# A change to a kernel

A Trainium2 kernel in raw Bass. Each change is traced through the code before it is run; then its result is given, and at the end why.

## The inputs

The reference program's inputs, by name, type and shape:

~~~text
L0_attn_a_x: float32 [8, 256, 128]
L0_attn_a_Wq: float32 [128, 128]
L0_attn_a_Wk: float32 [128, 128]
L0_attn_a_Wv: float32 [128, 128]
L0_attn_a_Wo: float32 [128, 128]
L0_attn_b_w_qkv: float32 [128, 3072]
L0_attn_b_w_out: float32 [1024, 128]
L0_ffn_gate_w: float32 [8, 128]
L0_ffn_gate_b: float32 [8]
L0_ffn_w1: float32 [8, 256, 128]
L0_ffn_b1: float32 [8, 256]
L0_ffn_w3: float32 [8, 256, 128]
L0_ffn_b3: float32 [8, 256]
L0_ffn_w2: float32 [8, 128, 128]
L0_ffn_b2: float32 [8, 128]
L0_ffn_sw1: float32 [256, 128]
L0_ffn_sb1: float32 [256]
L0_ffn_sw3: float32 [256, 128]
L0_ffn_sb3: float32 [256]
L0_ffn_sw2: float32 [128, 128]
L0_ffn_sb2: float32 [128]
L1_attn_a_W_Q: float32 [128, 128]
L1_attn_a_W_K: float32 [128, 128]
L1_attn_a_W_V: float32 [128, 128]
L1_attn_a_W_O: float32 [128, 128]
L1_attn_b_W_up: float32 [128, 256]
L1_attn_b_b_up: float32 [256]
L1_attn_b_conv_w: float32 [128, 3]
L1_attn_b_conv_b: float32 [128]
L1_attn_b_W_delta: float32 [128, 128]
L1_attn_b_b_delta: float32 [128]
L1_attn_b_W_B: float32 [128, 64]
L1_attn_b_b_B: float32 [64]
L1_attn_b_W_C: float32 [128, 64]
L1_attn_b_b_C: float32 [64]
L1_attn_b_A_log: float32 [128, 64]
L1_attn_b_D_skip: float32 [128]
L1_attn_b_W_down: float32 [128, 128]
L1_attn_b_b_down: float32 [128]
L1_ffn_gate_w: float32 [32, 128]
L1_ffn_w_gate_up: float32 [32, 128, 128]
L1_ffn_w_down: float32 [32, 64, 128]
L1_ffn_shared_w_gate_up: float32 [128, 128]
L1_ffn_shared_w_down: float32 [64, 128]
~~~

## The kernel

This version passes the check below. Parts that the changes do not touch are left out, as marked.

~~~python
from contextlib import ExitStack
import concourse.bass as bass
from concourse import mybir
LAYERS = 8
PASSES = 4
ALU = mybir.AluOpType
ACT = mybir.ActivationFunctionType
AX_X = mybir.AxisListType.X
F32 = mybir.dt.float32
BF16 = mybir.dt.bfloat16
F32R = mybir.dt.float32r
P = 128
T = 512
NT = T // P
L = 256
NB = T // L
H = 16
DA = 8
DB = 64
E0, K0 = 8, 2
E1, K1 = 32, 4
CAP = 128
ALPHA, LIMIT = 1.702, 7.0
WARM = {"first": 4, "features": 10, "parts": 24, "residual": 3}
BIG = 1e30
def layout(parts):
    at, where = 0, {}
    for name, width in parts:
        where[name] = (at, width)
        at += width
    return where, at
def tables():
    const = layout([("mean", P), ("centre", P), ("ident", P), ("eps", 1), ("cosq", L), ("sinq", L),
                    ("cosk", L), ("sink", L), ("keep", T), ("heads", P), ("hot", 2 * P), ("rows", 4),
                    ("seg0", NT * E0), ("seg1", NT * E1)])
    half = layout([("pick", 16 * P), ("lower", P), ("ones", P), ("hide", P),
                   ("identb", P)])
    groups = [
        layout([("wq", P), ("wk", P)] + [(f"{w}{e}", P) for w in ("wv", "wo") for e in range(DA)]),
        layout([("gate", E0), ("gate_b", E0), ("b1g", 9), ("b1l", 9), ("b3g", 9), ("b3l", 9), ("b2", P)]
# ... lines 41 to 47 stand in the diff
                ("skip", P), ("b_down", 1), ("a_log", 64)]),
    ]
    return const, half, groups
def up_tables():
    return [layout([(f"{w}{e}", P) for e in range(E0 + 1) for w in ("w1g", "w3g", "w1l", "w3l")]),
            layout([(f"{w}{p}", P) for p in range(E1 // 2) for w in ("g", "u")])]
class Core:
    def __init__(self, nc, ctx, const_in, half_in, weights_in, up_in):
        self.nc, self.ctx = nc, ctx
        self.const_in, self.half_in, self.weights_in, self.up_in = const_in, half_in, weights_in, up_in
        self.const_at, self.half_at, self.group_at = tables()
        sb = self.sb
        self.const = sb("const", [P, self.const_at[1]])
        self.half = sb("half", [P, self.half_at[1]], BF16)
        self.weights = {g: sb(f"weights{g}", [P, self.group_at[g][1]]) for g in (3, 4, 5)}
        self.up_at = up_tables()
        self.up_high, self.up_low, self.up_whole = {}, {}, {}
        self.x = sb("x_resid", [P, PASSES, T])
        self.xn = sb("x_norm", [P, 2, T])
        self.sq = sb("x_square", [P, T])
        self.xc = sb("x_centred", [P, T])
        self.a_neg = sb("a_neg", [P, 64])
        self.base = sb("base", [P, 2, E1])
        self.banks = ctx.enter_context(nc.psum_tensor("banks", [P, 8, 512], F32))
        self.bank = [self.banks[:, i, :] for i in range(8)]
        self.tokens = [ctx.enter_context(nc.semaphore(f"tokens{p}")) for p in range(PASSES)]
# ... lines 74 to 82 left out
    def sb(self, name, shape, dt=F32):
        return self.ctx.enter_context(self.nc.sbuf_tensor(name, shape, dt, side="left"))
    def hold_weights(self, ctx, groups):
        for g in groups:
            self.weights[g] = ctx.enter_context(
                self.nc.sbuf_tensor(f"weights{g}", [P, self.group_at[g][1]], F32, side="left"))
# ... lines 89 to 92 left out
    def hold_whole(self, ctx, n, side):
        self.up_whole[n] = ctx.enter_context(
            self.nc.sbuf_tensor(f"up_whole{n}", [P, self.up_at[n][1]], F32, side=side))
    def room(self, number):
        home, side = ExitStack(), ("right", "left")[number % 2]
        def sb(name, shape, dt=F32):
            return home.enter_context(self.nc.sbuf_tensor(f"{name}_{number}", shape, dt, side=side))
# ... lines 100 to 118 left out
    def w(self, g, name):
        at, width = self.group_at[g][0][name]
        return self.weights[g][:, at:at + width]
    def up_parts(self, n, name):
        at, width = self.up_at[n][0][name]
        return self.up_high[n][:, at:at + width], self.up_low[n][:, at:at + width]
    def semaphores(self, layer, names):
        self.generations.pop(0).close()
        self.generations.append(self.ctx.enter_context(ExitStack()))
        self.opened += 1
        return {n: self.generations[-1].enter_context(self.nc.semaphore(f"{layer}{self.opened}_{n}")) for n in names}
# ... lines 130 to 142 left out
class Chain:
    def __init__(self, sem):
        self.sem, self.count = sem, 0
    def on(self, engine):
        def link(ins):
            self.count += 1
            ins.then_inc(self.sem, 1)
            engine.wait_ge(self.sem, self.count)
        return link
class Following:
    def __init__(self, piece, engine, nxt, host):
        self.piece, self.engine, self.done = piece, engine, 0
        self.count = nxt.pieces if nxt else 0
        self.upto = nxt.within[host] if nxt else []
    def slot(self, n):
        while self.done < self.count and self.done < self.upto[n]:
            self.piece(self.engine, 0, self.done)
            self.done += 1
    def rest(self):
        while self.done < self.count:
            self.piece(self.engine, 0, self.done)
            self.done += 1
# ... lines 165 to 171 left out
def keep_clock(k, pe, n, bank=5):
    for _ in range(n):
        pe.matmul(k.bank[bank][:], k.h("identb"), k.half[:, 0:512], start=True, stop=True)
def turn_in(k, x_in, nxt):
# ... lines 176 to 178 left out
    with ExitStack() as ctx:
        tok = ctx.enter_context(nc.sbuf_tensor("tok_in", [P, PASSES, NT, P], F32, side="left"))
        block = ctx.enter_context(nc.Block(no_gpsimd_drain=True))
        @block.sync
        def _(sp):
            k.zero_stale(sp, s)
            first = k.const_at[0]["cosq"][0]
            sp.dma_start(tok[:, 0], x_in[0].rearrange("(j p) d -> p j d", p=P)).then_inc(k.tokens[0], 16)
            sp.dma_start(k.const[:, 0:first], k.const_in[:, 0:first]).then_inc(k.loaded_first, 16)
            for p in range(1, PASSES):
                sp.dma_start(tok[:, p], x_in[p].rearrange("(j p) d -> p j d", p=P)).then_inc(k.tokens[p], 16)
            k.load_tables(sp)
        @block.tensor
        def _(pe):
            pe.wait_ge(k.loaded_first, 16)
            def turn(p):
# ... lines 195 to 197 left out
                for j in range(NT):
                    ins = pe.transpose(k.bank[BANKS[p]][:, j * P:(j + 1) * P], tok[:, p, j, :], k.c("ident"))
# ... lines 200 to 226 left out
def cut_product(pe, out, weights, tokens):
    (w_high, w_low), (x_high, x_low) = weights, tokens
    pe.matmul(out, w_high, x_high, start=True, stop=False)
    pe.matmul(out, w_high, x_low, start=False, stop=False)
    return pe.matmul(out, w_low, x_high, start=False, stop=True)
PREP = ["n_cent", "n_sq", "n_copy", "n_var", "n_ln", "n_rstd", "n_out", "x_high", "x_low"]
# ... lines 233 to 239 left out
def prepare_scalar(k, act, s, p, n):
    if n == 0:
# ... lines 242 to 245 left out
        act.activation(k.xc[:], k.bank[7][:], ACT.Copy).then_inc(s["n_copy"], 1)
# ... lines 247 to 252 left out
def prepare_gpsimd(k, pool, s, p):
    pool.wait_ge(s["n_rstd"], p + 1)
    pool.tensor_tensor(k.xn[:, p % 2, :], k.xc[:], k.sq[:], ALU.mult).then_inc(s["n_out"], 1)
def cut_scalar(k, act, s, p, x_high):
    act.wait_ge(s["n_out"], p + 1)
    act.activation(x_high[:, p % 2, :], k.xn[:, p % 2, :], ACT.Copy).then_inc(s["x_high"], 1)
def cut_vector(k, dve, s, p, x_high, x_low):
    dve.wait_ge(s["x_high"], p + 1)
    dve.tensor_tensor(x_low[:, p % 2, :], k.xn[:, p % 2, :], x_high[:, p % 2, :].bitcast(F32), ALU.subtract) \
        .then_inc(s["x_low"], 1)
ROUTE = ["logits", "r_diff", "r_exp", "r_mask", "r_count", "r_cw", "r_turned", "r_rows", "r_kept"]
def route_logits(k, pe, s, p, g, experts):
    pe.wait_ge(s["n_out"], p + 1)
    for j in range(NT):
        ins = pe.matmul(k.bank[7][:, j * experts:(j + 1) * experts], k.xn[:, p % 2, j * P:(j + 1) * P],
                        k.w(g, "gate"), start=True, stop=True)
# ... lines 269 to 278 left out
def route_turn(k, pe, s, p, cw):
    pe.wait_ge(s["r_cw"], p + 1)
    rows = cw.shape[2]
    for j in range(NT):
        ins = pe.transpose(k.bank[7][0:rows, j * P:(j + 1) * P], cw[:, j, :], k.c("ident"))
    ins.then_inc(s["r_turned"], 1)
def route_halve(k, act, s, p, rows):
# ... lines 286 to 288 left out
    act.activation(rows[:], k.bank[7][0:rows.shape[0], :], ACT.Copy, scale=0.5).then_inc(s["r_rows"], 1)
def route_keep(sp, s, p, rows, kept):
    sp.wait_ge(s["r_rows"], p + 1)
    sp.dma_start(kept[p % 2], rows[:]).then_inc(s["r_kept"], 16)
# ... lines 293 to 296 left out
def route_vector(k, dve, s, link, buf, p, n, experts, choices, bias, seg, cap):
# ... lines 298 to 309 left out
    if n == 1:
# ... lines 311 to 313 left out
        link(dve.tensor_tensor(buf["score"][:], buf["exp"][:], spread(buf["sum"][:], full, 2), ALU.mult))
# ... lines 315 to 320 left out
    if n == 2:
        link(dve.tensor_reduce(buf["top"][:], buf["over"][:], AX_X, ALU.add))
        link(dve.tensor_scalar(buf["top"][:], buf["top"][:], -1.0, float(choices), ALU.mult, ALU.add))
        link(dve.tensor_tensor(buf["equal"][:], ranked[:], last, ALU.is_equal))
        link(dve.tensor_tensor_scan(flat(buf["rank"]), k.c(seg), flat(buf["equal"]), 0.0, ALU.mult, ALU.add))
        link(dve.tensor_tensor(buf["rank"][:], buf["rank"][:], spread(buf["top"][:], full, 2), ALU.is_le))
        link(dve.tensor_tensor(buf["equal"][:], buf["equal"][:], buf["rank"][:], ALU.mult))
        link(dve.tensor_tensor(buf["over"][:], buf["over"][:], buf["equal"][:], ALU.add))
    if n == 3:
# ... lines 330 to 333 left out
        ins = dve.tensor_tensor(cw, buf["score"][:], buf["over"][:], ALU.mult)
        if not cap:
            ins.then_inc(s["r_cw"], 1)
        else:
# ... lines 338 to 340 left out
            link(dve.tensor_tensor(cw, cw, spread(buf["sum"][:], full, 2), ALU.mult))
    if n == 4 and cap:
# ... lines 343 to 346 left out
        dve.tensor_tensor(cw, cw, buf["rank"][:], ALU.mult).then_inc(s["r_cw"], 1)
def route_buffers(k, sb, number, experts, width, base):
# ... lines 349 to 353 left out
    buf["rows"] = sb("r_rows", [experts, T])
# ... lines 355 to 358 left out
def linear_attention(k, number):
    nc = k.nc
    G, N = 0, DA
# ... lines 362 to 364 left out
    s = k.semaphores("lin", ["q", "k", "links", "q_low", "k_low", "feat", "ksum", "prod", "den", "floor", "inv", "qn",
                             "v", "kv", "state", "weighted", "y", "done", "keep", "up_high", "up_low"] + PREP)
    w = lambda name: k.w(G, name)
    links = Chain(s["links"])
    home, sb = k.room(number)
# ... lines 370 to 372 left out
    def tensor(pe, p, n):
# ... lines 374 to 381 left out
        if n == 2:
# ... lines 383 to 387 left out
            pe.matmul(k.bank[3][:], w("wq"), k.xn[:, p % 2, :], start=True, stop=True).then_inc(s["q"], 1)
            pe.matmul(k.bank[4][:], w("wk"), k.xn[:, p % 2, :], start=True, stop=True).then_inc(s["k"], 1)
# ... lines 390 to 420 left out
    def gpsimd(pool, p, n):
        if n == 1:
            prepare_gpsimd(k, pool, s, p)
        if n == 4:
            pool.wait_ge(s["ksum"], p + 1)
            pool.tensor_tensor(prod[:], ksum[:], q[:], ALU.mult).then_inc(s["prod"], 1)
        if n == 6:
            pool.wait_ge(s["inv"], p + 1)
            pool.tensor_tensor(qn[:, p % 2, :], q[:], inv[:], ALU.mult).then_inc(s["qn"], 1)
    def vector(dve, p, n):
# ... lines 431 to 442 left out
        if n == 4:
            dve.wait_ge(s["feat"], 2 * p + 2)
            dve.tensor_tensor_scan(ksum[:], k.bank[2][:], kk[:, p % 2, :], 0.0, ALU.mult, ALU.add) \
# ... lines 446 to 451 left out
    def run(nxt):
        kv, state = sb("lin_kv", [P, 2, T]), sb("lin_state", [P, 2, T])
        weighted = sb("lin_weighted", [P, 2, T])
        with nc.Block(no_gpsimd_drain=True) as block:
            programs(nxt, block, kv, state, weighted)
    def programs(nxt, block, kv, state, weighted):
# ... lines 458 to 463 left out
        def _(pe):
# ... lines 465 to 472 left out
            def value(g):
# ... lines 474 to 477 left out
                pe.matmul(k.bank[g % 2][:], w(f"wv{e}"), k.xn[:, p % 2, :], start=True, stop=True).then_inc(s["v"], 1)
            def project(g):
                p, e = g // N, g % N
                pe.wait_ge(s["weighted"], g + 1)
                if e == 0 and p >= 1:
                    pe.wait_ge(s["done"], p)
# ... lines 484 to 497 left out
        def _(act):
# ... lines 499 to 501 left out
            for p in range(1, PASSES):
                for n in range(3):
                    scalar(act, p, n)
                for cols in cuts[3 * p - 3:3 * p]:
                    act.activation(k.up_high[0][:, cols], k.up_whole[0][:, cols], ACT.Copy).then_inc(s["up_high"], 1)
# ... lines 507 to 509 left out
        def _(pool):
            follow = Following(nxt.gpsimd, pool, nxt, "lin")
            gpsimd(pool, 0, 6)
            for g in range(ALL):
# ... lines 514 to 519 left out
                pool.tensor_tensor(weighted[:, g % 2, :], state[:, g % 2, :], qn[:, p % 2, :], ALU.mult) \
# ... lines 521 to 532 left out
        def _(dve):
            follow = Following(nxt.vector, dve, nxt, "lin")
            def residual(p):
                dve.wait_ge(s["y"], N * (p + 1))
                dve.tensor_tensor(k.x[:, p, :], k.x[:, p, :], k.bank[6][:], ALU.add).then_inc(s["done"], 1)
            for g in range(ALL):
                p, e = g // N, g % N
                dve.wait_ge(s["v"], g + 1)
                dve.tensor_tensor(kv[:, g % 2, :], k.bank[g % 2][:], kk[:, p % 2, :], ALU.mult).then_inc(s["kv"], 1)
# ... lines 542 to 544 left out
                dve.tensor_tensor_scan(state[:, g % 2, :], k.bank[2][:], kv[:, g % 2, :], 0.0, ALU.mult, ALU.add) \
# ... lines 546 to 557 left out
def biased_ffn(k, number):
    nc = k.nc
    G, N, W = 1, E0 + 1, E0 + 1
    WIDE = 2
    PAIRS = ((0, 1), (2, 3), (4, 6))
    ALL = PASSES * N
    s = k.semaphores("ffn0", ["dve", "h", "cw0", "cw1", "h1", "h3", "gate", "linear", "tanh", "act", "down",
                              "cw_rows", "summed", "done"] + PREP + ROUTE)
    w = lambda name: k.w(G, name)
    links = Chain(s["dve"])
    home, sb = k.room(number)
# ... lines 569 to 571 left out
    x_high, x_low = sb("ffn0_x_high", [P, 2, T], F32R), sb("ffn0_x_low", [P, 2, T], F32R)
# ... lines 573 to 575 left out
    def spread_rows(sp, wide, p):
        for e in range(E0):
            c = p * E0 + e
            if c >= WIDE:
                ahead = c - WIDE
                sp.wait_ge(s["act"], ahead // E0 * N + ahead % E0 + 2)
            sp.dma_start(wide[:, c % WIDE, :], buf["kept"][p % 2, e].partition_broadcast(P)) \
                .then_inc(s[f"cw{c % WIDE}"], 16)
    def sync(sp, p):
        route_keep(sp, s, p, buf["rows"], buf["kept"])
# ... lines 586 to 600 left out
    def scalar(act, p, n):
# ... lines 602 to 605 left out
        if n == 3:
            cut_scalar(k, act, s, p, x_high)
        if n == 5:
            route_exp(act, s, p, buf)
        if n == 8:
            route_halve(k, act, s, p, buf["rows"])
            act.activation(cwr[0:W, p % 2, :], k.bank[7][0:W, :], ACT.Copy).then_inc(s["cw_rows"], 1)
# ... lines 613 to 615 left out
    def vector(dve, p, n):
# ... lines 617 to 621 left out
        if n == 3:
            cut_vector(k, dve, s, p, x_high, x_low)
# ... lines 624 to 627 left out
    def run(nxt):
        s1 = [sb(f"ffn0_s1{c}", [P, 2, T]) for c in "gl"]
        hg, hl = sb("ffn0_hg", [P, 2, T]), sb("ffn0_hl", [P, 2, T])
        th = sb("ffn0_th", [P, 2, T])
        p1 = sb("ffn0_p1", [P, T])
        a = sb("ffn0_a", [P, 2, T])
        wide = sb("ffn0_wide", [P, WIDE, T])
        with nc.Block(no_gpsimd_drain=True) as block:
            programs(nxt, block, s1, hg, hl, th, p1, a, wide)
    def programs(nxt, block, s1, hg, hl, th, p1, a, wide):
        @block.sync
        def _(sp):
            k.zero_stale(sp, s)
            for p in range(PASSES):
                if p:
                    sync(sp, p)
                spread_rows(sp, wide, p)
        @block.tensor
        def _(pe):
# ... lines 647 to 654 left out
            def up(g):
                p, e = g // N, g % N
                if e == 0:
                    pe.wait_ge(s["x_low"], p + 1)
                for n, (name, freed) in enumerate((("w1g", "h1"), ("w3g", "h3"), ("w1l", "h1"), ("w3l", "h3"))):
# ... lines 660 to 662 left out
                    cut_product(pe, k.bank[PAIRS[pair % 3][n % 2]][:], k.up_parts(0, f"{name}{expert(e)}"), (x_high[:, p % 2, :], x_low[:, p % 2, :])) \
                        .then_inc(s["h"], 1)
            def down(g):
                p, e = g // N, g % N
                pe.wait_ge(s["act"], g + 1)
                if e == 0 and p >= 1:
                    pe.wait_ge(s["done"], p)
                pe.matmul(k.bank[5][:], w(f"w2{expert(e)}"), a[:, g % 2, :], start=(e == 0), stop=False) \
                    .then_inc(s["down"], 1)
# ... lines 672 to 678 left out
            for g in range(ALL):
# ... lines 680 to 682 left out
                if g >= 1:
                    down(g - 1)
            down(ALL - 1)
# ... lines 686 to 688 left out
        def _(act):
# ... lines 690 to 701 left out
            for g in range(ALL):
# ... lines 703 to 705 left out
                act.wait_ge(s["gate"], g + 1)
                if g >= 2:
                    act.wait_ge(s["act"], g - 1)
                act.activation(th[:, g % 2, :], hg[:, g % 2, :], ACT.Tanh, scale=ALPHA / 2).then_inc(s["tanh"], 1)
# ... lines 710 to 717 left out
        def _(pool):
            follow = Following(nxt.gpsimd, pool, nxt, "ffn0")
            for g in range(ALL):
                pool.wait_ge(s["h3"], 2 * g + 1)
                pool.tensor_scalar(hg[:, g % 2, :], hg[:, g % 2, :], LIMIT, -BIG, ALU.min, ALU.max) \
                    .then_inc(s["gate"], 1)
# ... lines 724 to 732 left out
        def _(dve):
            link = links.on(dve)
            follow = Following(nxt.vector, dve, nxt, "ffn0")
            def hidden(g):
                e = g % N
                for c, h in enumerate((hg, hl)):
                    dve.wait_ge(s["h1"], 2 * g + c + 1)
                    dve.wait_ge(s["h"], 4 * g + 2 * c + 2)
                    dve.scalar_tensor_tensor(h[:, g % 2, :], k.bank[PAIRS[(2 * g + c) % 3][1]][:], w("b3" + "gl"[c])[:, expert(e):expert(e) + 1],
                                             s1[c][:, g % 2, :], ALU.add, ALU.mult).then_inc(s["h3"], 1)
            def residual(p):
                dve.wait_ge(s["summed"], p + 1)
                dve.tensor_tensor(k.x[:, p, :], k.x[:, p, :], k.bank[5][:], ALU.add).then_inc(s["done"], 1)
            hidden(0)
            hidden(1)
            for g in range(ALL):
                dve.wait_ge(s["tanh"], g + 1)
                link(dve.scalar_tensor_tensor(p1[:], th[:, g % 2, :], 1.0, hg[:, g % 2, :], ALU.add, ALU.mult))
                dve.wait_ge(s["linear"], g + 1)
                link(dve.scalar_tensor_tensor(p1[:], hl[:, g % 2, :], 1.0, p1[:], ALU.add, ALU.mult))
                if g + 2 < ALL:
                    hidden(g + 2)
                if g >= 2:
                    dve.wait_ge(s["down"], g - 1)
                if g % N == 0:
                    dve.tensor_scalar(a[:, g % 2, :], p1[:], 0.5, None, ALU.mult).then_inc(s["act"], 1)
                else:
                    c = g // N * E0 + g % N - 1
                    dve.wait_ge(s[f"cw{c % WIDE}"], 16 * (c // WIDE + 1))
                    dve.tensor_tensor(a[:, g % 2, :], p1[:], wide[:, c % WIDE, :], ALU.mult).then_inc(s["act"], 1)
# ... lines 763 to 771 left out
    return Stage(s, home, N, {"lin": (1, 2, 3, 4, 5, 6, 7, 9), "wide": (0,) * 7 + (1, 3, 3, 4, 5, 6, 7, 7, 8)},
                 tensor, scalar, gpsimd, vector, run, prepared, sync)
def rotary_attention(k, number):
# ... lines 775 to 781 left out
    s = k.semaphores("rot", ["proj", "roped", "q", "k", "km", "vm", "cleared", "scores", "max", "probs", "turned", "pt", "pv",
                             "links", "inv", "wide", "wide_t", "raw", "ot", "y", "done", "up_high", "up_low"] + PREP)
# ... lines 784 to 788 left out
    home, sb = k.room(number)
# ... lines 790 to 793 left out
    def tensor(pe, p, n):
        if n == 6:
# ... lines 796 to 800 left out
            if p >= 2:
                pe.wait_ge(s["done"], p - 1)
# ... lines 803 to 805 left out
        if 9 <= n - late(p) < 13:
# ... lines 807 to 810 left out
            pe.matmul(k.bank[7][:], w(("wq", "wqf", "wk", "wkf")[c]), k.xn[:, p % 2, :], start=True, stop=True) \
                .then_inc(s["proj"], 1)
        if n == 13 + late(p):
            pe.wait_ge(s["roped"], 4 * p + 4)
            for j in range(NT):
                ins = pe.matmul(k.bank[7][:, j * P:(j + 1) * P], k.xn[:, p % 2, j * P:(j + 1) * P], w("wv"),
                                start=True, stop=True)
            ins.then_inc(s["proj"], 1)
    def scalar(act, p, n):
# ... lines 820 to 823 left out
        if n == 13 + late(p):
            act.wait_ge(s["proj"], 5 * p + 5)
            act.wait_ge(s["cleared"], 1)
            for c in range(4):
                heads = vm[:, p % 2].rearrange("p t (j c) x -> p t j c x", c=4)
                ins = act.activation(heads[:, :, :, c, c * DA:(c + 1) * DA],
                                     k.bank[7][:].rearrange("p (t j c e) -> p t j c e", t=NT, j=4, c=4)[:, :, :, c, :],
                                     ACT.Copy)
            ins.then_inc(s["vm"], 1)
    def gpsimd(pool, p, n):
# ... lines 834 to 843 left out
        for c in {14: (0, 1), 15: (2, 3)}.get(n, ()):
            if c == 0:
                pool.wait_ge(s["k"], p + 1)
            pool.tensor_scalar(km[:, p % 2, c, :], kk[:], k.c("rows")[:, c:c + 1], 1.0, ALU.mult, ALU.mult) \
                .then_inc(s["km"], 1)
    def vector(dve, p, n):
        if 9 <= n - late(p) < 13:
# ... lines 851 to 856 left out
            dve.tensor_tensor(two((t1, t2)[c % 2][:]), two(k.bank[7]), table(("cosq", "sinq", "cosk", "sink")[c]),
                              ALU.mult).then_inc(s["roped"], 1)
    def run(nxt):
# ... lines 860 to 863 left out
        wide = sb("rot_wide", [P, NT, H, DA])
        raw, ot = sb("rot_raw", [P, T]), sb("rot_ot", [P, T])
        k.hold_whole(home, 1, "right")
        with nc.Block(no_gpsimd_drain=True) as block:
            programs(nxt, block, pin, pt, low, den, inv, wide, raw, ot)
    def programs(nxt, block, pin, pt, low, den, inv, wide, raw, ot):
# ... lines 870 to 876 left out
        def _(pe):
            follow = Following(nxt.tensor, pe, nxt, "rot")
            def ahead(p, n):
# ... lines 880 to 882 left out
                if n == 6:
                    pe.wait_ge(s["vm"], PASSES)
                    pe.wait_ge(s["done"], PASSES - 1)
# ... lines 886 to 928 left out
            def turn_shares(p):
                pe.wait_ge(s["wide"], p + 1)
# ... lines 931 to 934 left out
                for j in range(NT):
                    ins = pe.transpose(k.bank[7][:, j * P:(j + 1) * P],
                                       wide[:, j].rearrange("p h e -> p (h e)"), k.c("ident"))
# ... lines 938 to 980 left out
        def _(pool):
            follow = Following(nxt.gpsimd, pool, nxt, "rot")
            pool.wait_ge(k.up_loaded[1], 16)
            def widen(p):
                pool.wait_ge(s["inv"], p + 1)
                pool.tensor_copy(wide[:], spread(inv[:], [P, NT, H, DA], 3)).then_inc(s["wide"], 1)
# ... lines 987 to 1001 left out
        def _(dve):
# ... lines 1003 to 1008 left out
            def invert(p):
                dve.wait_ge(s["probs"], NS * (p + 1))
                if p >= 1:
                    dve.wait_ge(s["wide"], p)
# ... lines 1013 to 1016 left out
            def normalise(p):
# ... lines 1018 to 1021 left out
                dve.tensor_tensor(ot[:], raw[:], k.bank[7][:], ALU.mult).then_inc(s["ot"], 1)
            def residual(p):
                dve.wait_ge(s["y"], p + 1)
                dve.tensor_tensor(k.x[:, p, :], k.x[:, p, :], k.bank[7][:], ALU.add).then_inc(s["done"], 1)
# ... lines 1026 to 1056 left out
def wide_attention(k, number):
# ... lines 1058 to 1062 left out
    s = k.semaphores("wide", ["proj", "moved", "v", "v_in", "scores", "max", "probs", "rden", "scaled", "turned",
                              "pt", "pv", "ot", "y", "done"] + PREP)
# ... lines 1065 to 1067 left out
    home, sb = k.room(number)
# ... lines 1069 to 1077 left out
    def project(pe, n):
# ... lines 1079 to 1086 left out
        pe.matmul(k.bank[7][:], wcol(n % 2 * HP + pair % HP), k.xn[:, p % 2, :], start=True, stop=True) \
            .then_inc(s["proj"], 1)
        issued["proj"] = n + 1
    def values(pe, c):
# ... lines 1091 to 1096 left out
        pe.matmul(k.bank[7][:], k.xn[:, p % 2, j * P:(j + 1) * P], k.weights[G][:, first:first + 512],
                  start=True, stop=True).then_inc(s["v"], 1)
        issued["v"] = c + 1
    def move(act, n):
# ... lines 1101 to 1104 left out
        act.activation(part[:, r, :], k.bank[7][:], ACT.Copy,
# ... lines 1106 to 1134 left out
    def run(nxt):
# ... lines 1136 to 1139 left out
        with nc.Block(no_gpsimd_drain=True) as block:
            programs(nxt, block, pin, pt, low, den, rden, ot)
    def programs(nxt, block, pin, pt, low, den, rden, ot):
# ... lines 1143 to 1148 left out
        def _(pe):
            follow = Following(nxt.tensor, pe, nxt, "wide")
            def free_bank():
                if follow.done >= 1:
                    pe.wait_ge(nxt.s["n_copy"], 1)
                if follow.done >= 2:
                    pe.wait_ge(nxt.s["n_ln"], 1)
                if follow.done >= 5:
                    pe.wait_ge(nxt.s["r_diff"], 1)
            def scores(i):
# ... lines 1159 to 1163 left out
                for t in range(2):
                    for m in range(2):
                        rows = slice(64 * m, 64 * m + 64)
                        ins = pe.matmul(k.bank[2 * (i % 2) + m][:, t * L:(t + 1) * L],
                                        q[rows, r, b * L + t * P:b * L + (t + 1) * P],
                                        kk[rows, r, b * L:(b + 1) * L], start=True, stop=True)
# ... lines 1170 to 1180 left out
            def weigh(i):
# ... lines 1182 to 1186 left out
                if i % NS == 0 and p >= 1:
                    pe.wait_ge(s["done"], p)
# ... lines 1189 to 1233 left out
        def _(act):
            follow = Following(nxt.scalar, act, nxt, "wide")
            move(act, 2)
            for i in range(ALL + 2):
# ... lines 1238 to 1257 left out
                if i >= 2 and i % 2 == 1:
# ... lines 1259 to 1262 left out
                    act.activation(ot[:, pair % HP, :], k.bank[6][:], ACT.Copy).then_inc(s["ot"], 1)
            follow.rest()
        @block.gpsimd
        def _(pool):
            follow = Following(nxt.gpsimd, pool, nxt, "wide")
            for i in range(ALL):
                pool.wait_ge(s["rden"], i + 1)
                for m in range(2):
                    for t in range(2):
                        n, part = 2 * m + t, pin[:, i % RING, m, t * L:(t + 1) * L]
                        ins = pool.tensor_scalar(part, part, rden[:, i % RING, n:n + 1], 1.0, ALU.mult, ALU.mult)
# ... lines 1274 to 1280 left out
        def _(dve):
            follow = Following(nxt.vector, dve, nxt, "wide")
            def residual(p):
                dve.wait_ge(s["y"], p + 1)
                dve.tensor_tensor(k.x[:, p, :], k.x[:, p, :], k.bank[6][:], ALU.add).then_inc(s["done"], 1)
# ... lines 1286 to 1295 left out
                    dve.tensor_copy(pt[:, i % 2, 1, :], k.bank[5][:]).then_inc(s["pt"], 1)
                if 1 <= i <= ALL:
                    invert(i - 1)
                if i < ALL:
                    dve.wait_ge(s["scores"], i + 1)
                    dve.tensor_reduce(low[:, i % RING, :],
                                      k.banks[:, 2 * (i % 2):2 * (i % 2) + 2, :].rearrange("p m (t c) -> p (m t) c", c=L),
                                      AX_X, ALU.max, negate=True).then_inc(s["max"], 1)
                if 11 <= at_slot < 15 and p + 1 < PASSES:
                    store_values(dve, 8 * (p + 1) + at_slot - 11)
                if 3 <= at_slot < 7 and p < PASSES:
                    store_values(dve, 8 * p + 4 + at_slot - 3)
                if p == PASSES - 1:
                    follow.slot(at_slot)
                if i >= NS + 2 and (i - 2) % NS == 0 and i < ALL + 2:
                    residual(p - 1)
            residual(PASSES - 1)
            follow.rest()
    return Stage(s, home, 9, {"ffn0": (1, 2, 3, 4, 5, 6, 7, 8, 9)}, tensor, scalar, gpsimd, vector, run)
def capped_ffn(k, number):
    nc = k.nc
    G, N = 4, E1 // 2 + 1
    WIDE = 4
    UP = ((0, 1, 4), (2, 3, 6))
    RING, LAG = 5, 2
    ALL = PASSES * N
    s = k.semaphores("ffn1", ["dve", "g", "u", "cw0", "cw1", "cw2", "cw3", "tanh", "g_read", "u_read", "act", "down", "done",
                              "turned", "copied", "stored"] + PREP + ROUTE)
    w = lambda name: k.w(G, name)
    rows_of = lambda n: 64 if n == 0 else P
    links = Chain(s["dve"])
    home, sb = k.room(number)
    buf = route_buffers(k, sb, number, E1, E1, k.base[:, number // 7, :])
    x_high, x_low = sb("ffn1_x_high", [P, 2, T], F32R), sb("ffn1_x_low", [P, 2, T], F32R)
    def spread_rows(sp, wide, p):
        for n in range(1, N):
            c = p * (N - 1) + n - 1
            if c >= WIDE:
                before = c - WIDE
                sp.wait_ge(s["act"], before // (N - 1) * N + before % (N - 1) + 2)
            for half in range(2):
                sp.dma_start(wide[64 * half:64 * half + 64, c % WIDE, :],
                             buf["kept"][p % 2, 2 * n - 2 + half].partition_broadcast(64)).then_inc(s[f"cw{c % WIDE}"], 16)
    def sync(sp, p):
        route_keep(sp, s, p, buf["rows"], buf["kept"])
    def tensor(pe, p, n):
        if n == 0:
            if p == 0:
                pe.wait_ge(k.w_loaded[G], 16)
            if p >= 1:
                pe.wait_ge(s["r_rows"], p)
            prepare_tensor(k, pe, s, p, 0)
        if n == 2:
            prepare_tensor(k, pe, s, p, 1)
        if n == 5:
            route_logits(k, pe, s, p, G, E1)
        if n == 10:
            route_counts(k, pe, s, p, E1, buf["mask"])
        if n == 13:
            route_turn(k, pe, s, p, buf["cw"])
    def scalar(act, p, n):
        if n == 0:
            prepare_scalar(k, act, s, p, 0)
        if n == 2:
            prepare_scalar(k, act, s, p, 1)
        if n == 4:
            cut_scalar(k, act, s, p, x_high)
        if n == 6:
            route_exp(act, s, p, buf)
        if n == 14:
            route_halve(k, act, s, p, buf["rows"])
    def gpsimd(pool, p, n):
        if n == 3:
            prepare_gpsimd(k, pool, s, p)
    def vector(dve, p, n):
        link = links.on(dve)
        if n == 4:
            cut_vector(k, dve, s, p, x_high, x_low)
        for part, at in enumerate((5, 6, 7, 8, 11)):
            if n == at:
                route_vector(k, dve, s, link, buf, p, part, E1, K1, None, "seg1", True)
    def prepared(pe):
        pe.wait_ge(s["r_rows"], 1)
# ... lines 1379 to 1388 stand in the diff
            whole = lambda p: x_out[p].rearrange("(j p) d -> p j d", p=P)
            for p in range(PASSES):
                if p:
                    sync(sp, p)
                spread_rows(sp, wide, p)
                if nxt is None and p >= 2:
                    sp.wait_ge(s["copied"], p - 1)
                    sp.dma_start(whole(p - 2), tok[:, p - 2]).then_inc(s["stored"], 16)
            if nxt and nxt.sync:
                nxt.sync(sp, 0)
            if nxt is None:
                sp.wait_ge(s["copied"], PASSES - 1)
                sp.dma_start(whole(PASSES - 2), tok[:, PASSES - 2]).then_inc(s["stored"], 16)
                for half in range(2):
                    sp.wait_ge(s["copied"], PASSES + half)
                    sp.dma_start(whole(PASSES - 1)[:, 2 * half:2 * half + 2], tok[:, PASSES - 1, 2 * half:2 * half + 2]) \
                        .then_inc(s["stored"], 16)
                sp.wait_ge(s["stored"], 16 * (PASSES + 1))
        @block.tensor
        def _(pe):
            follow = Following(nxt and nxt.tensor, pe, nxt, "ffn1")
            def turn(p):
                pe.wait_ge(s["done"], p + 1)
                pe.wait_ge(s["r_rows"], min(p + 3, PASSES))
                if p >= 1:
                    pe.wait_ge(s["copied"], p)
                for j in range(NT):
                    bank = 4 if p + 1 == PASSES and j >= 2 else 7
                    ins = pe.transpose(k.bank[bank][:, j * P:(j + 1) * P], k.x[:, p, j * P:(j + 1) * P], k.c("ident"))
                    if p + 1 == PASSES and j == 1:
                        ins.then_inc(s["turned"], 1)
                ins.then_inc(s["turned"], 1)
            def ahead(p, n):
                if nxt is None and n == 0 and p >= 3:
                    pe.wait_ge(s["copied"], p - 2)
                if nxt is None and n == 15 and p >= 2:
                    turn(p - 2)
                if p < PASSES:
                    tensor(pe, p, n)
                    return
                if n == 0:
                    pe.wait_ge(s["r_rows"], PASSES)
                follow.slot(n)
            def up(g):
                p, n = g // N, g % N
                if n == 0:
# ... lines 1435 to 1450 stand in the diff
                if n == 0 and p >= 1:
                    pe.wait_ge(s["done"], p)
                rows = rows_of(n)
                pe.matmul(k.bank[5][:], w("sd" if n == 0 else f"d{n - 1}")[0:rows, :], a[0:rows, g % (LAG + 1), :],
                          start=(n == 0), stop=(n == N - 1)).then_inc(s["down"], 1)
            up(0)
            up(1)
            up(2)
            up(3)
            for g in range(ALL):
                if 1 <= g < ALL - 3:
                    up(g + 3)
                ahead(g // N + 1, g % N)
                if g >= LAG:
                    down(g - LAG)
            for g in range(ALL - LAG, ALL):
                down(g)
            follow.rest()
            keep_clock(k, pe, WARM["residual"], bank=3)
            if nxt is None:
                turn(PASSES - 1)
        @block.scalar
        def _(act):
            follow = Following(nxt and nxt.scalar, act, nxt, "ffn1")
            k.table(act, "exp_and_others")
            def take(p):
                act.wait_ge(s["turned"], p + 1)
                act.activation(tok[:, p].rearrange("p j d -> p (j d)"), k.bank[7][:], ACT.Copy).then_inc(s["copied"], 1)
            for g in range(ALL):
                rows, i = rows_of(g % N), g % 3
                act.wait_ge(s["g"], g + 1)
# ... lines 1482 to 1487 stand in the diff
                    follow.slot((g - 3) % N)
                if nxt is None and g >= 3 + N and (g - 3) % N == 15:
                    take((g - 3) // N - 1)
                k.table(act, "exp_and_others")
            follow.rest()
            if nxt is None:
                take(PASSES - 2)
                act.wait_ge(s["turned"], PASSES)
                act.activation(tok[:, PASSES - 1, 0:2].rearrange("p j d -> p (j d)"), k.bank[7][:, 0:2 * P], ACT.Copy) \
                    .then_inc(s["copied"], 1)
                act.wait_ge(s["turned"], PASSES + 1)
                act.activation(tok[:, PASSES - 1, 2:4].rearrange("p j d -> p (j d)"), k.bank[4][:, 2 * P:4 * P], ACT.Copy) \
                    .then_inc(s["copied"], 1)
            else:
                k.table(act, "natural_log_exp_and_others")
        @block.gpsimd
        def _(pool):
            follow = Following(nxt and nxt.gpsimd, pool, nxt, "ffn1")
            for p in range(1, PASSES):
                prepare_gpsimd(k, pool, s, p)
            follow.rest()
        @block.vector
        def _(dve):
            follow = Following(nxt and nxt.vector, dve, nxt, "ffn1")
            def hidden(g):
# ... lines 1513 to 1523 stand in the diff
                o = p1[:, g % RING, :]
                dve.wait_ge(s["u_read"], g + 1)
                if g >= LAG + 1:
                    dve.wait_ge(s["down"], g - LAG)
                if n == 0:
                    dve.tensor_scalar(a[0:64, g % (LAG + 1), :], o[0:64], 0.5, None, ALU.mult).then_inc(s["act"], 1)
                else:
                    dve.wait_ge(s[f"cw{c % WIDE}"], 32 * (c // WIDE + 1))
                    dve.tensor_tensor(a[:, g % (LAG + 1), :], o, wide[:, c % WIDE, :], ALU.mult).then_inc(s["act"], 1)
            def residual(p):
                dve.wait_ge(s["down"], (p + 1) * N)
                dve.tensor_tensor(k.x[:, p, :], k.x[:, p, :], k.bank[5][:], ALU.add).then_inc(s["done"], 1)
            hidden(0)
            hidden(1)
            weigh(0)
            hidden(2)
            hidden(3)
            for g in range(ALL):
                if 1 <= g < ALL - 3:
                    hidden(g + 3)
                if g:
                    weigh(g)
# ... lines 1546 to 1556 left out
def state_space(k, number):
# ... lines 1558 to 1567 left out
    s = k.semaphores("ssm", ["bx", "dx_in", "pdbx", "cleared", "left", "left_in", "right", "right_in", "conv", "x", "delta", "z", "e", "u",
                             "ln", "b", "b_in", "c", "c_in", "gate", "ready", "rest", "split", "packed0", "packed1", "packed2", "packed3",
                             "bc", "a", "da", "dbx", "h", "hc", "red", "gated", "down", "dve", "acts", "resets", "done"] + PREP)
    w = lambda name: k.w(G, name)
    links, acts = Chain(s["dve"]), Chain(s["acts"])
    home, sb = k.room(number)
    two = lambda ap: ap.rearrange("p (b t) -> p b t", b=NB)
    left = sb("ssm_left", [P, NB, L + 2])
    right, gate = sb("ssm_right", [P, T]), sb("ssm_gate", [P, 2, T])
# ... lines 1577 to 1593 left out
    def tensor(pe, p, n):
        if n == 9:
# ... lines 1596 to 1600 left out
            if p >= 2:
                pe.wait_ge(s["done"], p - 1)
# ... lines 1603 to 1605 left out
        if n == 18:
            pe.wait_ge(s["n_out"], p + 1)
            pe.matmul(k.bank[7][:], w("left"), k.xn[:, p % 2, :], start=True, stop=True).then_inc(s["left"], 1)
        if n == 20:
            pe.wait_ge(s["left_in"], p + 1)
            pe.matmul(k.bank[7][:], w("right"), k.xn[:, p % 2, :], start=True, stop=True).then_inc(s["right"], 1)
# ... lines 1612 to 1627 left out
    def scalar(act, p, n):
# ... lines 1629 to 1643 left out
        if n == 23:
# ... lines 1645 to 1649 left out
            act.activation(gate[:, p % 2, :], right[:], ACT.Silu).then_inc(s["gate"], 1)
# ... lines 1651 to 1673 left out
        if n in (42, 43):
# ... lines 1675 to 1679 left out
            act.activation(parts[:, v, 0, :], (delta, dx)[v][:], ACT.Copy).then_inc(s["split"], 1)
        if n in (50, 51, 56, 57):
            part, v = (n - 44) // 6, (n - 44) % 6
            act.wait_ge(s["rest"], 4 * p + 2 * (part - 1) + v + 1)
            act.activation(parts[:, v, part, :], rest[:, v, :], ACT.Copy).then_inc(s["split"], 1)
# ... lines 1685 to 1692 left out
    def vector(dve, p, n):
# ... lines 1694 to 1697 left out
        if n == 14 and p == 0:
            dve.wait_ge(s["a"], 1)
            dve.tensor_scalar(k.a_neg[:], k.a_neg[:], -1.0, None, ALU.mult).then_inc(s["a"], 1)
# ... lines 1701 to 1708 left out
        if n == 41:
            dve.wait_ge(s["ready"], 2 * p + 1)
            dve.tensor_tensor(dx[:], delta[:], xs[:, p % 2, :], ALU.mult).then_inc(s["ready"], 1)
    def run(nxt):
# ... lines 1713 to 1716 left out
        with nc.Block(no_gpsimd_drain=True) as block:
            programs(nxt, block, gated, dbx, dxs, pdbx, h, hc)
    def programs(nxt, block, gated, dbx, dxs, pdbx, h, hc):
# ... lines 1720 to 1727 left out
        def _(pe):
# ... lines 1729 to 1757 left out
            def project(p):
# ... lines 1759 to 1763 left out
                pe.matmul(k.bank[7][:], w("down"), gated[:], start=True, stop=True).then_inc(s["down"], 1)
            pe.wait_ge(s["resets"], 1)
            spread_dx(0)
            for i in range(ALL + LAG):
# ... lines 1768 to 1777 left out
                elif i < ALL:
                    if i % NP == 8:
                        pe.wait_ge(s["done"], PASSES - 1)
# ... lines 1781 to 1785 left out
        def _(act):
            follow = Following(nxt.scalar, act, nxt, "ssm")
            act.wait_ge(s["a"], 2)
            for i in range(ALL):
                if i + 1 < ALL and by_pool(i + 1):
# ... lines 1791 to 1794 left out
                    act.activation(dxs[:, m % 2, :], k.bank[DELTA_X[(i + 1) % AHEAD]][:], ACT.Copy).then_inc(s["dx_in"], 1)
# ... lines 1796 to 1804 left out
        def _(pool):
            follow = Following(nxt.gpsimd, pool, nxt, "ssm")
            for i in range(ALL):
# ... lines 1808 to 1812 left out
                pool.tensor_tensor(hc[:, i % LAG, :], h[:, i % HOLD, :], cm[:, i // NP % 2, :], ALU.mult) \
# ... lines 1814 to 1819 left out
                if j < ALL and by_pool(j):
# ... lines 1821 to 1825 left out
                    pool.tensor_tensor(pdbx[:, m % 2, :], dxs[:, m % 2, :], bm[:, j // NP % 2, :], ALU.mult) \
# ... lines 1827 to 1829 left out
        def _(dve):
# ... lines 1831 to 1836 left out
            def finish(p):
                dve.wait_ge(s["red"], NP * (p + 1))
                dve.wait_ge(s["gate"], p + 1)
                dve.tensor_tensor(gated[:], gate[:, p % 2, :], k.bank[5][:], ALU.mult).then_inc(s["gated"], 1)
            def residual(p):
                dve.wait_ge(s["down"], p + 1)
                dve.scalar_tensor_tensor(k.x[:, p, :], k.bank[7][:], w("b_down"), k.x[:, p, :], ALU.add, ALU.add) \
                    .then_inc(s["done"], 1)
            for i in range(ALL + 1):
                if i < ALL and not by_pool(i):
# ... lines 1847 to 1851 left out
                    dve.tensor_tensor(dbx[:, i % AHEAD, :], k.bank[DELTA_X[i % AHEAD]][:], bm[:, i // NP % 2, :], ALU.mult) \
                        .then_inc(s["dbx"], 1)
                if i >= 1:
# ... lines 1855 to 1863 left out
                    dve.tensor_tensor_scan(h[:, n % HOLD, :], k.bank[DELTA[n % AHEAD]][:], product, 0.0,
                                           ALU.mult, ALU.add).then_inc(s["h"], 1)
# ... lines 1866 to 1877 left out
    return Stage(s, home, NP, {"ffn1": (10, 14, 15, 20, 22, 23, 26, 29, 32, 35, 39, 42, 44, 48, 52, 54, NP)},
                 tensor, scalar, gpsimd, vector, run, sync=sync)
def hybrid_kernel(nc, x_in, const_in, half_in, weights_in, up_in, x_out):
    with ExitStack() as ctx:
# ... lines 1882 to 1885 left out
        k.s_in = k.semaphores("turn_in", ["turned", "copied"])
# ... lines 1887 to 1889 left out
        for n in range(LAYERS):
# ... lines 1891 to 1896 left out
            else:
                present.run(None, x_out)
# ... lines 1899 to 1903 left out
def kernel(**inputs):
# ... lines 1905 to 1912 left out
    def put(packed, where, name, a, rows=slice(0, P)):
        at, width = where[name]
        packed[rows, at:at + width] = a
# ... lines 1916 to 1935 left out
    put(const, const_at[0], "rows", (idx[:, None] // DA % 4 == np.arange(4)[None, :]))
# ... lines 1937 to 1940 left out
    put(const, const_at[0], "seg1", np.tile(np.arange(E1) != 0, NT)[None, :])
# ... lines 1942 to 1958 left out
    def lay(g, name, a):
        at, width = group_at[g][0][name]
        packs[g][:a.shape[0], at:at + width] = a
    for name, key in (("wq", "Wq"), ("wk", "Wk")):
        lay(0, name, v[f"L0_attn_a_{key}"].T)
    for e in range(DA):
        lay(0, f"wv{e}", v["L0_attn_a_Wv"][idx // DA * DA + e].T)
        lay(0, f"wo{e}", v["L0_attn_a_Wo"].T[idx // DA * DA + e])
    lay(1, "gate", v["L0_ffn_gate_w"].T)
    lay(1, "gate_b", np.broadcast_to(v["L0_ffn_gate_b"], (P, E0)))
    lay(1, "b2", np.concatenate([v["L0_ffn_b2"], v["L0_ffn_sb2"][None]], 0))
    w1 = np.concatenate([v["L0_ffn_w1"], v["L0_ffn_sw1"][None]], 0)
    w3 = np.concatenate([v["L0_ffn_w3"], v["L0_ffn_sw3"][None]], 0)
    w2 = np.concatenate([v["L0_ffn_w2"], v["L0_ffn_sw2"][None]], 0)
    b1 = np.concatenate([v["L0_ffn_b1"], v["L0_ffn_sb1"][None]], 0)
    b3 = np.concatenate([v["L0_ffn_b3"], v["L0_ffn_sb3"][None]], 0)
    for name, b in (("b1", b1), ("b3", b3)):
        lay(1, name + "g", b[:, 0::2].T)
        lay(1, name + "l", b[:, 1::2].T)
    for e in range(E0 + 1):
        for name, a in (("w1", w1), ("w3", w3)):
            lay_up(0, f"{name}g{e}", a[e, 0::2].T)
            lay_up(0, f"{name}l{e}", a[e, 1::2].T)
        lay(1, f"w2{e}", w2[e].T)
    lay(2, "wqkv", v["L0_attn_b_w_qkv"])
    lay(2, "wout", v["L0_attn_b_w_out"].reshape(8, P, P).transpose(1, 0, 2).reshape(P, 8 * P))
    flip = (idx // DA) * DA + (idx % DA + DA // 2) % DA
    for name, key in (("wq", "W_Q"), ("wk", "W_K"), ("wv", "W_V"), ("wo", "W_O")):
        lay(3, name, v[f"L1_attn_a_{key}"].T)
    lay(3, "wqf", v["L1_attn_a_W_Q"][flip].T)
# ... lines 1989 to 1996 stand in the diff
        lay_up(1, f"u{p}", np.concatenate([gu[2 * p][:, 64:], gu[2 * p + 1][:, 64:]], 1))
        lay(4, f"d{p}", np.concatenate([dn[2 * p], dn[2 * p + 1]], 0))
    m = {key[len("L1_attn_b_"):]: a for key, a in v.items() if key.startswith("L1_attn_b_")}
    lay(5, "left", m["W_up"][:, :P])
    lay(5, "right", m["W_up"][:, P:])
    lay(5, "delta", m["W_delta"])
    lay(5, "wb", np.concatenate([m["W_B"], m["W_B"]], 1))
    lay(5, "wc", np.concatenate([m["W_C"], m["W_C"]], 1))
    lay(5, "down", m["W_down"])
    lay(5, "b_left", m["b_up"][:P, None])
    lay(5, "b_right", m["b_up"][P:, None])
    for tap in range(3):
        lay(5, f"conv{tap}", np.diag(m["conv_w"][:, tap]))
    lay(5, "conv_b", m["conv_b"][:, None])
    lay(5, "b_delta", m["b_delta"][:, None])
    lay(5, "b_b", np.concatenate([m["b_B"], m["b_B"]], 0)[:, None])
    lay(5, "b_c", np.concatenate([m["b_C"], m["b_C"]], 0)[:, None])
    lay(5, "skip", np.diag(m["D_skip"]))
    lay(5, "b_down", m["b_down"][:, None])
    lay(5, "a_log", m["A_log"].reshape(4, 2, 16, 64).transpose(1, 3, 0, 2).reshape(P, 64))
    x = v["L0_attn_a_x"]
    passes = x.shape[0] // NB
# ... lines 2019 to 2029 left out
~~~

## The check

Each version is built for the chip and then run in the instruction-level simulator with its race detector on. The run must end, and the outputs must be finite and agree with the reference within bounds. A version can fail by a data race, a semaphore race, a deadlock, NaN or inf, wrong values, a read of memory that it has not written, or a refusal by the build. The simulator fills memory that was never written with NaN and refuses most reads of bytes that still belong to an earlier tile.

## Change 1, to the kernel above

~~~diff
--- before.py
+++ after.py
@@ -41,7 +41,7 @@
                + [(f"w2{e}", P) for e in range(E0 + 1)]),
         layout([("wqkv", 3 * H * DB), ("wout", H * DB)]),
         layout([("wq", P), ("wqf", P), ("wk", P), ("wkf", P), ("wv", P), ("wo", P)]),
-        layout([("gate", E1), ("sg", 64), ("su", 64), ("sd", P)]
+        layout([("gate", E1), ("sgu", P), ("sd", P)]
                + [(f"d{p}", P) for p in range(E1 // 2)]),
         layout([("left", P), ("right", P), ("delta", P), ("wb", P), ("wc", P), ("down", P), ("b_left", 1),
                 ("b_right", 1), ("conv0", P), ("conv1", P), ("conv2", P), ("conv_b", 1), ("b_delta", 1), ("b_b", 1), ("b_c", 1),
@@ -1379,10 +1379,10 @@
     def run(nxt, x_out=None):
         tok = sb("tok_out", [P, PASSES, NT, P]) if nxt is None else None
         th, p1, a = sb("ffn1_th", [P, 3, T]), sb("ffn1_p1", [P, RING, T]), sb("ffn1_a", [P, LAG + 1, T])
-        wide = sb("ffn1_wide", [P, WIDE, T])
+        wide, su = sb("ffn1_wide", [P, WIDE, T]), sb("ffn1_su", [64, T])
         with nc.Block(no_gpsimd_drain=True) as block:
-            programs(nxt, block, th, p1, a, wide, tok, x_out)
-    def programs(nxt, block, th, p1, a, wide, tok, x_out):
+            programs(nxt, block, th, p1, a, su, wide, tok, x_out)
+    def programs(nxt, block, th, p1, a, su, wide, tok, x_out):
         @block.sync
         def _(sp):
             k.zero_stale(sp, s)
@@ -1435,16 +1435,16 @@
                     pe.wait_ge(s["n_out"], p + 1)
                 if n == 1:
                     pe.wait_ge(s["x_low"], p + 1)
+                if n == 0:
+                    if g >= 3:
+                        pe.wait_ge(s["g_read"], g - 2)
+                    pe.matmul(k.bank[UP[0][g % 3]][:], w("sgu"), k.xn[:, p % 2, :], start=True, stop=True).then_inc(s["g"], 1)
+                    return
                 for m, sem in enumerate("gu"):
                     if g >= 3:
                         pe.wait_ge(s[sem + "_read"], g - 2)
-                    out = k.bank[UP[m][g % 3]]
-                    if n == 0:
-                        ins = pe.matmul(out[0:64, :], w("s" + sem), k.xn[:, p % 2, :], start=True, stop=True)
-                    else:
-                        ins = cut_product(pe, out, k.up_parts(1, f"{sem}{n - 1}"),
-                                          (x_high[:, p % 2, :], x_low[:, p % 2, :]))
-                    ins.then_inc(s[sem], 1)
+                    cut_product(pe, k.bank[UP[m][g % 3]], k.up_parts(1, f"{sem}{n - 1}"),
+                                (x_high[:, p % 2, :], x_low[:, p % 2, :])).then_inc(s[sem], 1)
             def down(g):
                 p, n = g // N, g % N
                 pe.wait_ge(s["act"], g + 1)
@@ -1482,6 +1482,10 @@
                 if g >= 3:
                     act.wait_ge(s["g_read"], g - 2)
                 act.activation(th[0:rows, i, :], k.bank[UP[0][i]][0:rows, :], ACT.Tanh, scale=0.5).then_inc(s["tanh"], 1)
+                if g % N == 0:
+                    if g:
+                        act.wait_ge(s["u_read"], g - N + 1)
+                    act.activation(su[:], k.bank[UP[0][i]][64:P, :], ACT.Copy).then_inc(s["u"], 1)
                 if g >= 3 and (g - 3) // N + 1 < PASSES:
                     scalar(act, (g - 3) // N + 1, (g - 3) % N)
                 elif g >= 3:
@@ -1513,11 +1517,14 @@
                 rows = slice(0, rows_of(g % N))
                 i, o = g % 3, p1[:, g % RING, :]
                 dve.wait_ge(s["tanh"], g + 1)
+                if g % N == 0:
+                    dve.wait_ge(s["u"], g + 1)
                 dve.scalar_tensor_tensor(o[rows], th[rows, i, :], 1.0, k.bank[UP[0][i]][rows, :], ALU.add, ALU.mult) \
                     .then_inc(s["g_read"], 1)
                 dve.wait_ge(s["g_read"], g + 1)
                 dve.wait_ge(s["u"], g + 1)
-                dve.tensor_tensor(o[rows], o[rows], k.bank[UP[1][i]][rows, :], ALU.mult).then_inc(s["u_read"], 1)
+                other = su[:] if g % N == 0 else k.bank[UP[1][i]][rows, :]
+                dve.tensor_tensor(o[rows], o[rows], other, ALU.mult).then_inc(s["u_read"], 1)
             def weigh(g):
                 p, n = g // N, g % N
                 c = p * (N - 1) + n - 1
@@ -1989,8 +1996,7 @@
     lay(3, "wkf", v["L1_attn_a_W_K"][flip].T)
     gu, dn = v["L1_ffn_w_gate_up"], v["L1_ffn_w_down"]
     lay(4, "gate", v["L1_ffn_gate_w"].T)
-    lay(4, "sg", v["L1_ffn_shared_w_gate_up"][:, :64])
-    lay(4, "su", v["L1_ffn_shared_w_gate_up"][:, 64:])
+    lay(4, "sgu", v["L1_ffn_shared_w_gate_up"])
     lay(4, "sd", v["L1_ffn_shared_w_down"])
     for p in range(E1 // 2):
         lay_up(1, f"g{p}", np.concatenate([gu[2 * p][:, :64], gu[2 * p + 1][:, :64]], 1))
~~~

### Trace

**Step 1. Hunks in order.**
1. `tables`: group 4 replaces `("sg", 64), ("su", 64)` with `("sgu", P)`.
2. `run`/`programs`: new SBUF tensor `su`, `[64, T]` F32, passed in the same position at call and definition.
3. `up(g)`: for `n == 0`, one matmul with `w("sgu")` fills all 128 partitions of `UP[0][g % 3]`. It increments `g` and returns. The `u` increment and the `u_read` wait of that group are gone. Other groups are unchanged in effect.
4. Scalar: for `g % N == 0`, a Copy from partitions 64..127 of `UP[0][i]` to `su`, a wait on `u_read` from the second trip, and an increment of `u`.
5. `hidden(g)`: for `n == 0`, an early wait on `u`, and the product takes `su` instead of `UP[1][i]`.
6. Host: `sgu` is laid from the whole shared matrix.

**Step 2. Layout and host data.** The old width is 32 + 64 + 64 + 128 and the new one 32 + 128 + 128, both 288 before the `d` tables, so later offsets are unmoved. The old lays took `[:, :64]` and `[:, 64:]`; the new one puts the same columns side by side. Output partitions 0..63 therefore hold the gate half and 64..127 the up half. The names `w("sg")` and `w("su")` were formed in the removed line `w("s" + sem)`, and no printed use is left. This closes.

**Step 3. Operands.** The matmul writes 512 F32 columns, one whole bank, on 128 partitions, with `start=True, stop=True`. The Copy reads PSUM from partition 64 and writes SBUF from partition 0, 64 partitions each. ScalarE may read PSUM and write SBUF; the Trainium skill states no rule that these two starts must be equal. In the DVE product, `o[rows]` and `su[:]` are both SBUF and both start at partition 0, so the hazard of two SBUF inputs starting in different quadrants is absent. The first DVE operation has one SBUF input and one PSUM input, both from partition 0. Does `su` fit? It adds 2 KiB per partition; the total cannot be formed from the printed lines.

**Step 4. Bank reuse without the `u_read` wait.** Group 17 has slot 17 % 3 = 2 and skips bank `UP[1][2]` = 6. Bank 6 was last filled by group 14. Its next writer is group 20, which waits `u_read >= 18`, and that covers the read of group 14. For slot 0, group 0 leaves bank `UP[1][0]` = 2 alone, and group 3 waits `u_read >= 1`. Nothing is uncovered there.

**Step 5. Reuse of `su`.** At g = 17 the scalar engine waits `u_read >= 17 - 17 + 1 = 1`, which `hidden(0)` raises after its product has read `su`. At g = 34 it waits for 18 and at g = 51 for 35. Each value belongs to the preceding user of `su`. The write-after-read side closes, and none of these waits can cycle, since those groups are far behind.

**Step 6. Who increments `u` now?** Two engines:
- PE, for groups with `n != 0`: `.then_inc(s[sem], 1)` after `cut_product`.
- ACT, for groups 0, 17, 34, 51: `.then_inc(s["u"], 1)` after the Copy.

The total is still 4 × 17 = 68. The question is whether value g + 1 still identifies group g.

**Step 7. First trips by hand.** PE issues `up(0)`, `up(1)`, `up(2)`, `up(3)` ahead of its main loop.
- `up(0)`: matmul into bank 0, `g` = 1, no `u` increment.
- `up(1)`: waits `x_low >= 1`. The guard `if g >= 3` is false, so neither `g_read` nor `u_read` is waited on. The products go to banks 1 and 3, and `u` gains 1.
- `up(2)`: likewise, banks 4 and 6, and `u` gains 1 more.
- `up(3)`: waits `g_read >= 1`, so it depends on `hidden(0)`.

ACT at g = 0 waits `g >= 1`, runs Tanh on bank 0, then the Copy, then increments `u`.

DVE in `hidden(0)` waits `tanh >= 1`, then `u >= 1`. That 1 can be ACT's Copy or PE's group 1. Nothing in `up(1)` or `up(2)` waits for the Copy: its waits concern `x_low` only. With PE's two increments, `u` can be 2 with the Copy still running.

**Step 8. Does another wait restore the order?** `tanh >= 1` is attached to the Tanh, which precedes the Copy on ACT; it says nothing of the Copy's completion. `g_read >= 1` is DVE's own increment. The second `dve.wait_ge(s["u"], g + 1)` repeats the same value. Hence no line proves that `su` is written before the product reads it. ACT being a strict FIFO orders Copy after Tanh, not Copy before DVE.

**Step 9. Consequence on bank 0.** If DVE passes on PE's increment, its first operation raises `g_read` to 1. `up(3)` then passes and writes bank `UP[0][0]` = 0 over all 128 partitions, while the Copy may still read partitions 64..127. That is an unordered PSUM access following from the same ambiguous wait. DVE reading partitions 0..63 beside ACT at 64..127 alone would be in different quadrants, which the PSUM page allows.

**Step 10. Middle trip, g = 17.** Groups 0..16 bring `u` to 17. PE can run `up(18)` (waits `g_read >= 16`) and `up(19)` (waits `g_read >= 17`) before `hidden(17)` finishes. `up(18)` can raise `u` to 18 before ACT's Copy, so `u >= 18` is ambiguous again. At g = 51 the same holds: `up(52)` and `up(53)` wait `g_read` 50 and 51, not 52.

**Step 11. Could the program stop instead?** ACT's Copy needs only the matmul and an older `u_read`. PE's groups need older reads. All 68 increments occur, so every wait is eventually met. No hang appears.

**Step 12. Weighing.** Layout, operands, `su` reuse and the skipped bank hold. The fault is `u`: PE and ACT both increment it with no order between them, and `u >= 1` in `hidden(0)` can be met by either. The structure is present on every schedule. Actual stale or NaN data in `su` needs PE to beat the Copy: six matmuls of 512 columns against two activations of 512 elements, a close matter. The detector is thus expected to report the ambiguous semaphore before the data effects (unordered `su` read, bank 0 overwrite) matter. A plain data race report is the runner-up; lack of space for `su` is a lesser, unresolved possibility.

Verdict before the run: it fails with a semaphore race (chance of passing: 4 in 100).

### Result

The version failed with a semaphore race.

~~~text
SemaphoreRace: DVE (I-12877) waits for semaphore $135 ffn17_u >= 1, which can be met by PE (I-11774) (incremented it to 1) and also by Activation (I-12548) (incremented it to 3): on hardware the wait may pass after either.
~~~

## Trying a fix

Steps 6 and 7 found it: ffn17_u >= 1 in hidden(0) is met by PE's group 1 (count 1) or by Activation's Copy (here count 3, after groups 1 and 2). The Copy needs its own semaphore; PE's waits must then count only groups with n != 0.

~~~diff
--- before.py
+++ after.py
@@ -1320,5 +1320,5 @@
     RING, LAG = 5, 2
     ALL = PASSES * N
-    s = k.semaphores("ffn1", ["dve", "g", "u", "cw0", "cw1", "cw2", "cw3", "tanh", "g_read", "u_read", "act", "down", "done",
+    s = k.semaphores("ffn1", ["dve", "g", "u", "su", "cw0", "cw1", "cw2", "cw3", "tanh", "g_read", "u_read", "act", "down", "done",
                               "turned", "copied", "stored"] + PREP + ROUTE)
     w = lambda name: k.w(G, name)
@@ -1486,5 +1486,5 @@
                     if g:
                         act.wait_ge(s["u_read"], g - N + 1)
-                    act.activation(su[:], k.bank[UP[0][i]][64:P, :], ACT.Copy).then_inc(s["u"], 1)
+                    act.activation(su[:], k.bank[UP[0][i]][64:P, :], ACT.Copy).then_inc(s["su"], 1)
                 if g >= 3 and (g - 3) // N + 1 < PASSES:
                     scalar(act, (g - 3) // N + 1, (g - 3) % N)
@@ -1519,9 +1519,10 @@
                 dve.wait_ge(s["tanh"], g + 1)
                 if g % N == 0:
-                    dve.wait_ge(s["u"], g + 1)
+                    dve.wait_ge(s["su"], g // N + 1)
                 dve.scalar_tensor_tensor(o[rows], th[rows, i, :], 1.0, k.bank[UP[0][i]][rows, :], ALU.add, ALU.mult) \
                     .then_inc(s["g_read"], 1)
                 dve.wait_ge(s["g_read"], g + 1)
-                dve.wait_ge(s["u"], g + 1)
+                if g % N:
+                    dve.wait_ge(s["u"], g - g // N)
                 other = su[:] if g % N == 0 else k.bank[UP[1][i]][rows, :]
                 dve.tensor_tensor(o[rows], o[rows], other, ALU.mult).then_inc(s["u_read"], 1)
~~~

Only ACT raises su, to 1 through 4, and only PE raises u: group 1 gives 1, group 16 gives 16, group 18 gives 17, matching g - g // N. The su wait precedes the operation that raises g_read, so it also guards bank 0. Each ffn1 stage needs one more semaphore, whose total rests partly on left-out lines. A hidden wait on u, or a data fault masked before, is a small risk; a pass is likely. Chance of passing: 90 in 100.

The patched version passed the check.

The pass confirms all three hunks together; none was tested alone, and the patched version was not run on a chip. The recounted waits on `u`, which the try calls PE's, are DVE's waits for PE's increments. The patch cures the fault: `su` is read, and bank 0 released through `g_read`, only after the Copy. The wait for the Copy before the first DVE operation was already in the change, so no overlap or part of the change is given up. The printed code shows no other place to mend.

## Why change 1 failed

A wait that either of two unordered increments may meet is refused; the rule comes from the message. Before the change PE made every `u` increment, in group order, so `u >= g + 1` could only mean that group g was complete.

A chip could be harmed too: the code lets DVE read `su` before it is written, and lets `up(3)` overwrite bank 0 under the Copy. Neither effect was shown by a run.

The trace in hindsight. The forecast was right. Steps 6 and 7 decided it, and both hold. The recount gives 64 PE increments plus 4 from ACT, 68 in all. The doubt about room for `su` is settled, because the patched version keeps that tensor and passes. The differing start partitions of the Copy passed build and simulator there too.

To carry over. When a change moves some increments of a counted semaphore to another engine, check for each wait whether some increment that it is not meant to count is ordered neither after the wait nor after the increments that it counts. If there is one, either add that order or give the moved producer its own semaphore and recount the remaining waits.
